# A change to a kernel

A Trainium2 kernel in raw Bass. Each change is traced through the code before it is run; then its result is given, and at the end why.

## The inputs

From the reference program:

~~~python
kernel_name = 'mk_recurrent_d1_jaxref_r8_47ee75'
~~~

The reference program's inputs, by name, type and shape:

~~~text
L0_attn_x: float32 [4, 512, 256]
L0_attn_log_decay: float32 [16]
L0_attn_Wq: float32 [256, 256]
L0_attn_Wk: float32 [256, 256]
L0_attn_Wv: float32 [256, 256]
L0_attn_Wo: float32 [256, 256]
L0_attn_Wg1: float32 [256, 16]
L0_attn_Wg2: float32 [16, 256]
L0_attn_norm_w: float32 [256]
L0_ffn_input2: float32 [256, 256]
L0_ffn_scale: float32 []
L0_ffn_scale1: float32 []
~~~

## The kernel

This version passes the check below. Parts that the changes do not touch are left out, as marked.

~~~python
from contextlib import ExitStack
import concourse.bass as bass
from concourse import mybir
F32 = mybir.dt.float32
F32R = mybir.dt.float32r
BF16 = mybir.dt.bfloat16
I32 = mybir.dt.int32
ALU = mybir.AluOpType
ACT = mybir.ActivationFunctionType
AX_X = mybir.AxisListType.X
P = 128
EPS = 1e-5
def layer_kernel(nc, x, log_decay, Wq, Wk, Wv, Wo, Wg1, Wg2, norm_w, W2, scale, scale1, out):
    B, N, D = x.shape
    H = log_decay.shape[0]
    E = D // H
    NB = N // P
    KH = D // P
    HH = H // KH
    C = P // 2
    GR = Wg1.shape[1]
    S = 2
    T = S * P
    W = KH * T
    PAIRS = B // S
    STEPS = PAIRS * NB
# ... lines 27 to 32 stand in the diff
    with ExitStack() as ctx:
        def sb(name, shape, dt=F32):
            return ctx.enter_context(nc.sbuf_tensor(name, shape, dt))
        def sem(name):
            return ctx.enter_context(nc.semaphore(name))
        x_sb = sb("x_sb", [P, B * NB, D])
        w_f32 = sb("w_f32", [P, 3, KH, D])
        w_hi = sb("w_hi", [P, 3, KH, D], F32R)
        w_lo = sb("w_lo", [P, 3, KH, D], F32R)
        wo_f32 = sb("wo_f32", [P, KH, D])
        wo_scaled = sb("wo_scaled", [P, KH, D])
        wo_hi = sb("wo_hi", [P, KH, D], F32R)
        wo_lo = sb("wo_lo", [P, KH, D], F32R)
# ... lines 46 to 48 left out
        wg1_b = sb("wg1_b", [P, KH, P], F32R)
        wg2_f32 = sb("wg2_f32", [P, D])
        wg2_hi = sb("wg2_hi", [P, D], F32R)
        minus_53 = sb("minus_53", [P, 1])
        minus_third = sb("minus_third", [P, 1])
# ... lines 54 to 60 stand in the diff
        w2_f32 = sb("w2_f32", [P, KH, D])
        w2_y = sb("w2_y", [P, KH, D])
        w2_m = sb("w2_m", [P, KH, D])
        w2_q = sb("w2_q", [P, KH, D], BF16)
        w2_over = sb("w2_over", [P, KH, D], BF16)
        w2_fp8 = sb("w2_fp8", [P, KH, D], BF16)
# ... lines 67 to 92 left out
        head_sum = sb("head_sum", [P, KH, P])
# ... lines 94 to 121 left out
        gate_tanh = sb("gate_tanh", [P, 2, 2, 4 * C])
        ffn_silu = sb("ffn_silu", [P, 3, S * D])
# ... lines 124 to 131 left out
        og = sb("og", [P, 2, 2, 4 * C])
        og_sq = sb("og_sq", [P, 2, 4 * C])
# ... lines 134 to 139 left out
        sg = sb("sg", [P, 2, S * D])
        y = sb("y", [P, 3, S, D])
        b_s = ctx.enter_context(nc.psum_tensor("b_s", [P, 1024], F32))
        b_o = ctx.enter_context(nc.psum_tensor("b_o", [P, 1024], F32))
        b_x = ctx.enter_context(nc.psum_tensor("b_x", [P, 512], F32))
        b_q = ctx.enter_context(nc.psum_tensor("b_q", [P, 512], F32))
        b_kv = ctx.enter_context(nc.psum_tensor("b_kv", [P, 1024], F32))
        b_k = b_kv[:, 0:512]
        b_v = b_kv[:, 512:1024]
        ps_score = [b_s[:, 0:512], b_s[:, 512:1024], b_o[:, 0:512], b_o[:, 512:1024]]
        ps_over = b_s[:, 0:W]
        ps_ffn = b_s[:, 0:512].rearrange("p (s n) -> p s n", s=S)
        ps_gate = b_s[:, 512:1024].rearrange("p (k t) -> p k t", k=KH)
        ps_o = b_o[:].rearrange("p (c z) -> p c z", c=2)[:, :, 0:256]
        ps_xT = b_x[:].rearrange("p (k t) -> p k t", k=KH)
        ps_sum, rs_var, rs_half, rs_err, rs_full, rs_pair = (b_x[:, m * C:m * C + C] for m in range(6))
        ps_rs = b_x[:].rearrange("p (k t) -> p k t", k=KH)
        ps_q = b_q[:].rearrange("p (k t) -> p k t", k=KH)
        ps_out = b_q[:].rearrange("p (s n) -> p s n", s=S)
        ps_ffn0 = b_q[:].rearrange("p (s n) -> p s n", s=S)
        ps_u = [b[:, 0:W // 2].rearrange("p (k s e) -> p k s e", k=KH, s=S) for b in (b_q, b_k)]
        ps_k = b_k[:].rearrange("p (s n) -> p s n", s=S)
        ps_kT = b_k[:].rearrange("p (k t) -> p k t", k=KH)
        ps_k0 = b_v[:].rearrange("p (s n) -> p s n", s=S)
        ps_v = b_v[:].rearrange("p (s n) -> p s n", s=S)
        ps_g1T = b_v[:, 0:T]
        ps_spread = b_v[:, 0:KH * P].rearrange("p (k t) -> p k t", k=KH)
        ps_u_last = b_x[:, W // 2:W].rearrange("p (k s e) -> p k s e", k=KH, s=S)
        ps_o_last = b_kv[:].rearrange("p (c z) -> p c z", c=2)[:, :, 0:256]
# ... lines 169 to 175 stand in the diff
        s_x = [sem(f"x_loaded_{n}") for n in range(4)]
        s_w = [sem(f"w{name}_loaded") for name in "qkv"]
        s_wg1 = sem("wg1_loaded")
        s_wg2 = sem("wg2_loaded")
        s_w2 = sem("w2_loaded")
        s_wo = sem("wo_loaded")
        s_ld = sem("log_decay_loaded")
        s_scale = [sem(f"scale{n}_loaded") for n in range(2)]
# ... lines 184 to 211 left out
        s_y4 = sem("e4_y_ready")
# ... lines 213 to 234 left out
        s_gate = sem("gate_tanh_ready")
        s_ffnps = sem("ffn_in_psum")
        s_ffn = sem("ffn_silu_ready")
        s_score = sem("scores_in_psum")
        s_probs = sem("probs_ready")
# ... lines 240 to 242 left out
        s_mid = sem("state_mid_ready")
        s_end = sem("state_end_ready")
        s_ownmid = sem("own_mid_ready")
        s_ownend = sem("own_end_ready")
        s_owncross = [[sem(f"own_cross_loaded_{p}_{n}") for n in range(2)] for p in range(PAIRS)]
# ... lines 248 to 258 stand in the diff
        s_on = sem("on_ready")
        s_onlast = sem("last_on_halves_ready")
        s_onhi = sem("on_hi_ready")
        s_onlo = sem("on_lo_ready")
        s_outps = sem("out_in_psum")
        s_sg = sem("sg_ready")
# ... lines 265 to 267 left out
        s_y = sem("y_ready")
        s_stored = [sem(f"y_stored_{n}") for n in range(2)]
        def need(eng, s, v):
            if v > 0:
                eng.wait_ge(s, v)
        def known(n):
            return 0 <= n < STEPS
# ... lines 275 to 278 left out
        def x_tiles(n):
            first = S * NB * pair(n) + pos(n)
            return slice(first, first + NB + 1, NB)
# ... lines 282 to 285 left out
        def masks(n):
            return 4 + 3 * n
# ... lines 288 to 291 left out
        def _(sp):
# ... lines 293 to 296 left out
            sp.dma_start(ld_row[:], log_decay.unsqueeze(0).broadcast_to([P, H])).then_inc(s_ld, 16)
            load_w(0, Wq)
            load_w(1, Wk)
            sp.dma_start(scales[:, 0:1], scale.unsqueeze(0).broadcast_to([P, 1])).then_inc(s_scale[0], 16)
# ... lines 301 to 306 left out
            sp.dma_start(scales[:, 1:2], scale1.unsqueeze(0).broadcast_to([P, 1])).then_inc(s_scale[1], 16)
# ... lines 308 to 313 left out
            for kk in range(KH):
                sp.dma_start(nw_col[:, kk:kk + 1], norm_w[kk * P:kk * P + P].unsqueeze(1)).then_inc(s_wo, 16)
# ... lines 316 to 327 left out
            def store(n):
                sp.wait_ge(s_y, n + 1)
# ... lines 330 to 349 left out
        def _(pool):
# ... lines 351 to 398 left out
            def add_x(n):
                pool.wait_ge(s_sg, n + 1)
                need(pool, s_stored[n % 2], 16 * (n // 2))
                g.tensor_tensor(y[:, n % 2], sg[:, n % 2].rearrange("p (s d) -> p s d", s=S), x_sb[:, x_tiles(n), :], ALU.add).then_inc(s_y, 1)
            def mask_copy(n):
                pool.wait_ge(s_copied, n)
                pool.wait_ge(s_ops, n)
                g.tensor_tensor(probs[:, 1], scores_copy[:].rearrange("p (s z) -> p s z", s=S),
                                decay_mask[:, 1].unsqueeze(1).broadcast_to([P, S, 4 * C]), ALU.mult).then_inc(s_poolprobs, 1)
# ... lines 408 to 416 left out
            g.memset(eps_col[:], EPS).then_inc(s_pool, 1)
# ... lines 418 to 423 left out
            g.affine_select(out=own_head[:], in_=ones_row[:], compare_op=ALU.is_ge, fill=0.0, base=0,
                            pattern=[[-E, HH]], channel_multiplier=1).then_inc(s_pool, 1)
            pool.wait_ge(s_pool, 8)
            g.affine_select(out=own_head[:], in_=own_head[:], compare_op=ALU.is_ge, fill=0.0, base=E - 1,
                            pattern=[[E, HH]], channel_multiplier=-1).then_inc(s_pool, 1)
            pool.wait_ge(s_pool, 9)
            g.tensor_scalar(lag[C:P], lag[C:P], float(C), 1.0, ALU.add, ALU.mult).then_inc(s_lag, 1)
            pool.wait_ge(s_lag, 1)
            g.tensor_scalar(pos_col[0:C], pos_col64[0:C], -float(C), 1.0, ALU.add, ALU.mult).then_inc(s_pool, 1)
            pool.wait_ge(s_pool, 10)
            g.tensor_scalar(pos_col[C:P], pos_col64[C:P], 1.0, 0.0, ALU.mult, ALU.add).then_inc(s_pool, 1)
            pool.wait_ge(s_pool, 11)
            g.memset(head_sum[:], 0.0).then_inc(s_pool, 1)
# ... lines 437 to 464 left out
            for n in range(1, STEPS - 1):
# ... lines 466 to 469 left out
                if n > 1:
                    add_x(n - 2)
# ... lines 472 to 476 left out
                own_state_end(n)
                decay_k(n + 1)
                if known(n + 3):
                    norm_factors(n + 3)
# ... lines 481 to 487 stand in the diff
            def normalise(n):
                u = n % 2
                act.wait_ge(s_shift, n + 1)
                need(act, s_xTps, n - 1)
                tiles = x_tiles(n)
                a.activation(xn[:, u, 0], x_sb[:, tiles.start, :], ACT.Identity, bias=shift[:, u, 0:1], scale=rstd[:, u, 0:1])
                a.activation(xn[:, u, 1], x_sb[:, tiles.start + NB, :], ACT.Identity, bias=shift[:, u, 1:2],
                             scale=rstd[:, u, 1:2]).then_inc(s_xn, 1)
            def high_xT(n):
                act.wait_ge(s_xTps, n + 1)
                need(act, s_vps, n - 1)
                a.activation(xT_hi[:, n % 2], ps_xT, ACT.Copy).then_inc(s_xThi, 1)
            def scale_y(n):
                act.wait_ge(s_xTlo, n + 1)
                need(act, s_e4sum, n - 1)
                a.activation(e4_y[:, n % 2].rearrange("p (k t) -> p k t", k=KH), ps_xT, ACT.Copy, scale=scales[:, 0:1]).then_inc(s_y4, 1)
# ... lines 504 to 507 left out
            def silu_q_parity(n):
                need(act, s_score, n - 1)
                for par in range(2):
                    a.activation(q_par[:, n % 2, par], ps_q, ACT.Silu, scale=head_parity[:, par:par + 1]).then_inc(s_qpar, 1)
            def find_over(n):
                act.wait_ge(s_e4q, n + 1)
                act.wait_ge(s_probs, masks(max(n, 1) - 1))
                need(act, s_ffn, n - 1)
                need(act, s_xqT, n)
                a.activation(ps_over, e4_q[:], ACT.Copy, scale=E4_OVER).then_inc(s_over, 1)
# ... lines 518 to 522 left out
            def silu_v(n):
                act.wait_ge(s_vps, n + 1)
                need(act, s_ops, n - 1)
                dst = v_par[:, n % 2].rearrange("p (q c) -> p q c", q=2)[:, :, 0:W].rearrange("p q (a b e) -> p q a b e", a=H, b=2)[:, :, :, 0, :]
                src = b_v[:].rearrange("p (a b e) -> p b a e", a=H, b=2)
                a.activation(dst, src, ACT.Silu).then_inc(s_v, 1)
            def high_g1(n):
                act.wait_ge(s_g1ps, n + 1)
                need(act, s_gateps, n)
                a.activation(g1T[:], ps_g1T, ACT.Copy).then_inc(s_g1hi, 1)
            def gate(n):
                act.wait_ge(s_gateps, n + 1)
                need(act, s_og, n - 1)
                dst = gate_tanh[:, n % 2].rearrange("p c (z t) -> p z c t", z=KH * S)
                src = ps_gate.rearrange("p k (s c t) -> p (k s) c t", s=S, c=2)
                a.activation(dst, src, ACT.Tanh, scale=0.5).then_inc(s_gate, 1)
            def silu_ffn(n):
                act.wait_ge(s_ffnps, 2 - n if n < 2 else n + 1)
                need(act, s_sg, n - 2)
                src = b_q[:] if n == 0 else ps_score[0]
                a.activation(ffn_silu[:, n % 3], src, ACT.Silu, scale=descale[:, 0:1]).then_inc(s_ffn, 1)
            def copy_kT(n):
                act.wait_ge(s_kTps, n + 1)
                need(act, s_score, n - 1)
                a.activation(kT[:, n % 2], ps_kT, ACT.Copy).then_inc(s_kT, 1)
            def copy_scores(n):
                act.wait_ge(s_score, n + 1)
                need(act, s_poolprobs, n - 1)
                a.activation(scores_copy[:], ps_score[1], ACT.Copy).then_inc(s_copied, 1)
            def square_o(n):
# ... lines 553 to 566 stand in the diff
                a.activation(on_hi[:], on[:, n % 2], ACT.Copy).then_inc(s_onhi, 1)
            def high_w(n):
                act.wait_ge(s_w[n], 16)
                a.activation(w_hi[:, n], w_f32[:, n], ACT.Copy).then_inc(s_whi[n], 1)
            act.wait_ge(s_pool, 4)
            a.activation(table_load[:, 0:1], eps_col[:, 0:1], ACT.Exp)
            for u in range(2):
                a.activation(v_par[:, u], eps_col[:, 0:1].broadcast_to([P, 2 * (W + E)]), ACT.Copy, scale=0.0).then_inc(s_vzero, 1)
            act.wait_ge(s_dvec, 1)
            for half in range(KH):
                a.activation(q_decay[:, half], pos_row[:].rearrange("p b c -> p (b c)"), ACT.Exp,
                             scale=ld_col[:, half:half + 1]).then_inc(s_actc, 1)
            a.activation(chunk_decay[:], ld_col[:], ACT.Exp, scale=float(C)).then_inc(s_actc, 1)
            a.activation(k_decay[:], k_logdecay[:], ACT.Exp).then_inc(s_actc, 1)
            act.wait_ge(s_shift, 1)
            a.activation(xn[:, 0, 0], x_sb[:, x_tiles(0).start, :], ACT.Identity, bias=shift[:, 0, 0:1], scale=rstd[:, 0, 0:1]).then_inc(s_xn, 1)
# ... lines 583 to 598 left out
            a.activation(w2_y[:], w2_f32[:], ACT.Copy, scale=scales[:, 1:2]).then_inc(s_w2q, 1)
# ... lines 600 to 605 left out
            a.activation(wg2_hi[:], wg2_f32[:], ACT.Copy).then_inc(s_g2w, 1)
# ... lines 607 to 617 left out
            a.activation(w2_over[:], w2_q[:], ACT.Copy, scale=E4_OVER).then_inc(s_w2q, 1)
# ... lines 619 to 628 left out
            for kk in range(KH):
                a.activation(wo_scaled[:, kk], wo_f32[:, kk], ACT.Copy, scale=nw_col[:, kk:kk + 1]).then_inc(s_woready, 1)
            for n in range(1, STEPS):
                nxt = known(n + 1)
                if known(n + 2):
                    normalise(n + 2)
                copy_scores(n)
                if nxt:
# ... lines 637 to 641 left out
                    if n == 1:
                        for kk in range(KH):
                            a.activation(wo_hi[:, kk], wo_f32[:, kk], ACT.Copy, scale=nw_col[:, kk:kk + 1]).then_inc(s_woready, 1)
# ... lines 645 to 648 left out
                if known(n + 2):
                    high_xT(n + 2)
                    scale_y(n + 2)
                if nxt:
                    copy_kT(n + 1)
                if nxt:
                    silu_ffn(n + 1)
                if n == STEPS - 2:
                    act.wait_ge(s_ffn, STEPS)
# ... lines 658 to 665 stand in the diff
            def stats(n):
                if n > 0:
                    dve.wait_ge(s_x[n] if n < PAIRS else s_x[2 + pair(n)], 16 if n < PAIRS else 32)
                tiles = x_tiles(n)
                for s in range(S):
# ... lines 671 to 682 left out
            def exponent(n):
                dve.wait_ge(s_y4, n + 1)
# ... lines 685 to 689 left out
            def put_nan(n):
                dve.wait_ge(s_over, n + 1)
                need(dve, s_ffnps, n - 1 if n != 2 else 2)
                v.scalar_tensor_tensor(out=xqT[:, n % 2].rearrange("p k t -> p (k t)"), in0=ps_over, scalar=0.0, in1=e4_q[:],
                                       op0=ALU.mult, op1=ALU.add).then_inc(s_xqT, 1)
# ... lines 695 to 697 left out
            def mask(n, r):
                dve.wait_ge(s_score, n + 1)
                need(dve, s_ops, n)
                v.tensor_tensor(probs[:, r], ps_score[r].rearrange("p (s z) -> p s z", s=S),
                                decay_mask[:, r].unsqueeze(1).broadcast_to([P, S, 4 * C]), ALU.mult).then_inc(s_probs, 1)
            def add_state_mid(n):
# ... lines 704 to 707 left out
                if pos(n) == 0:
                    v.tensor_copy(state_mid[:, p], u_ps[0]).then_inc(s_mid, 1)
                else:
                    dve.wait_ge(s_end, ends(n - PAIRS))
                    for half in range(KH):
                        st = v.scalar_tensor_tensor(out=state_mid[:, p, half], in0=state_end[:, p, half], scalar=chunk_decay[:, half:half + 1],
                                                    in1=u_ps[0][:, half], op0=ALU.mult, op1=ALU.add)
                    st.then_inc(s_mid, 1)
            def add_state_end(n):
# ... lines 717 to 719 left out
                dve.wait_ge(s_mid, mids(n))
                need(dve, s_ownend, n - PAIRS + 1)
                for half in range(KH):
                    st = v.scalar_tensor_tensor(out=state_end[:, p, half], in0=state_mid[:, p, half], scalar=chunk_decay[:, half:half + 1],
                                                in1=ps_u[1][:, half], op0=ALU.mult, op1=ALU.add)
                st.then_inc(s_end, 1)
            def gate_o(n):
                dve.wait_ge(s_ops, n + 1)
# ... lines 728 to 735 stand in the diff
                dve.wait_ge(s_rs, RS_STEPS * n + 1)
                v.tensor_scalar(og_rs[:].bitcast(I32), rs_var.bitcast(I32), -0.5, float(0x5F1FFFF9), ALU.mult, ALU.add).then_inc(s_rs, 1)
            def root_step(n):
                dve.wait_ge(s_rs, RS_STEPS * n + 2)
                v.scalar_tensor_tensor(out=rs_half, in0=og_rs[:], scalar=-0.703952253, in1=rs_var, op0=ALU.mult, op1=ALU.mult).then_inc(s_rs, 1)
                dve.wait_ge(s_rs, RS_STEPS * n + 3)
                v.tensor_tensor(rs_err, rs_half, og_rs[:], ALU.mult).then_inc(s_rs, 1)
                dve.wait_ge(s_rs, RS_STEPS * n + 4)
                v.scalar_tensor_tensor(out=og_rs[:], in0=rs_err, scalar=0.703952253 * 2.38924456, in1=og_rs[:],
                                       op0=ALU.add, op1=ALU.mult).then_inc(s_rs, 1)
            def root_cubic(n):
                dve.wait_ge(s_rs, RS_STEPS * n + 5)
                v.tensor_tensor(rs_half, rs_var, og_rs[:], ALU.mult).then_inc(s_rs, 1)
                dve.wait_ge(s_rs, RS_STEPS * n + 6)
                v.tensor_tensor(rs_err, rs_half, og_rs[:], ALU.mult).then_inc(s_rs, 1)
            def root_full(n):
                dve.wait_ge(s_rs, RS_STEPS * n + 8)
                v.scalar_tensor_tensor(out=rs_full, in0=rs_half, scalar=20.0 / 9.0, in1=og_rs[:], op0=ALU.add, op1=ALU.mult).then_inc(s_rs, 1)
            def root_pair(n):
                dve.wait_ge(s_rs, RS_STEPS * n + 9)
                v.tensor_copy(rs_hi[:], rs_full).then_inc(s_rs, 1)
                dve.wait_ge(s_rs, RS_STEPS * n + 10)
                v.scalar_tensor_tensor(out=rs_pair, in0=rs_hi[:].bitcast(F32), scalar=head_parity[:, 1:2], in1=rs_full,
# ... lines 759 to 761 left out
                v.tensor_tensor(rs_spread[:], rs_pair.unsqueeze(1).broadcast_to([P, 4, C]),
                                own_block[:].unsqueeze(2).broadcast_to([P, 4, C]), ALU.mult).then_inc(s_spread, 1)
            def head_norm(n):
                dve.wait_ge(s_rsps, n + 1)
                dve.wait_ge(s_og, n + 1)
# ... lines 767 to 795 stand in the diff
                                ps_rs_last[s].rearrange("p (k c t) -> p k c t", k=KH, c=2), ALU.mult).then_inc(s_onlast, 1)
            def product_last(s):
                n = STEPS - 1
                dve.wait_ge(s_outps, n * S + s + 1)
                dve.wait_ge(s_ffn, n + 1)
                cols = slice(s * D, s * D + D)
                v.tensor_tensor(ps_prod_last[s], ps_last[s], ffn_silu[:, n % 3, cols], ALU.mult).then_inc(s_lastsg, 1)
            def add_x_last(s):
                n = STEPS - 1
                dve.wait_ge(s_lastsg, s + 1)
                v.tensor_tensor(y[:, 2, s], ps_prod_last[s], x_sb[:, x_tiles(n).start + NB * s, :], ALU.add).then_inc(s_lasty, 1)
            def product(n):
# ... lines 808 to 814 stand in the diff
            dve.wait_ge(s_pool, 9)
            v.tensor_reduce(head_parity[:, 0:1], own_head[:].rearrange("p (a b) -> p a b", b=2)[:, :, 0], AX_X, ALU.add).then_inc(s_hpar, 1)
            v.tensor_tensor(own_block[:], own_head[:].rearrange("p (a b) -> p a b", b=2)[:, :, 0],
                            own_head[:].rearrange("p (a b) -> p a b", b=2)[:, :, 1], ALU.add)
            v.tensor_tensor(own_quad[:], own_head[:, 0:4], own_head[:, 4:8], ALU.add)
            dve.wait_ge(s_hpar, 1)
            v.tensor_scalar(head_parity[:, 1:2], head_parity[:, 0:1], -1.0, 1.0, ALU.mult, ALU.add).then_inc(s_hpar, 1)
            stats(0)
            dve.wait_ge(s_mv, 1)
            v.tensor_scalar(var_eps[:], mean_var[:, 0, :, 1], EPS, None, ALU.add).then_inc(s_ve, 1)
# ... lines 825 to 829 left out
            v.tensor_reduce(ld_col[:], ld_own[:], AX_X, ALU.add)
# ... lines 831 to 838 left out
            for half in range(KH):
                hs = v.tensor_scalar(head_sum[:, half].rearrange("p (j z) -> p j z", j=8)[:, :, half * HH:half * HH + HH],
                                     own_head[:].unsqueeze(1).broadcast_to([P, 8, HH]), 0.5, None, ALU.mult)
# ... lines 842 to 845 left out
            v.tensor_scalar(xn[:, 0, 1], x_sb[:, x_tiles(0).start + NB, :], rstd[:, 0, 1:2], shift[:, 0, 1:2], ALU.mult, ALU.add).then_inc(s_xnfirst, 1)
            low_w(0)
            dve.wait_ge(s_dvec, 2)
            v.tensor_tensor(lag_logdecay[:], lag_clamped[:].unsqueeze(1).broadcast_to([P, H, C]),
                            ld_units[:].unsqueeze(2).broadcast_to([P, H, C]), ALU.mult).then_inc(s_laglog, 1)
# ... lines 851 to 855 left out
            v.tensor_tensor(decay_mask[:].rearrange("p r (i c) -> p (r i) c", i=4), lag_decay[:],
                            not_ahead[:].unsqueeze(1).broadcast_to([P, H, C]), ALU.mult).then_inc(s_decay, 1)
# ... lines 858 to 863 left out
            for w in (wg1_a, wg1_b):
                v.tensor_copy(w[:, :, g1_cols].rearrange("p k (r z) -> p k r z", r=3)[:, :, :, 0:GR],
                              wg1_f32[:].unsqueeze(2).broadcast_to([P, KH, 3, GR])).then_inc(s_g1w, 1)
# ... lines 867 to 880 left out
            v.scalar_tensor_tensor(out=wg2_stack[:], in0=wg2_hi[:].bitcast(F32), scalar=minus_third[:, 0:1], in1=wg2_f32[:],
                                   op0=ALU.mult, op1=ALU.add).then_inc(s_g2w, 1)
# ... lines 883 to 887 left out
            v.tensor_tensor(w2_m[:], w2_y[:], w2_f32[:], ALU.add).then_inc(s_w2sum, 1)
# ... lines 889 to 892 left out
            v.scalar_tensor_tensor(out=w2_q[:], in0=w2_f32[:], scalar=-1.0, in1=w2_m[:], op0=ALU.mult, op1=ALU.add).then_inc(s_w2q, 1)
            low_g1(1)
            v.reciprocal(inv_scales[:], scales[:]).then_inc(s_dvec, 1)
# ... lines 896 to 898 left out
            v.scalar_tensor_tensor(out=w2_fp8[:], in0=w2_over[:], scalar=0.0, in1=w2_q[:], op0=ALU.mult, op1=ALU.add).then_inc(s_w2q, 1)
# ... lines 900 to 906 left out
            v.tensor_scalar(own_first[:], own_block[:], head_parity[:, 0:1], None, ALU.mult).then_inc(s_ownfirst, 1)
            exponent(2)
            magic(2)
            for n in range(1, STEPS - 1):
# ... lines 911 to 923 left out
                if known(n + 3):
                    stats(n + 3)
                if known(n + 2):
                    low_xT(n + 2)
                gate_o(n)
                if known(n + 2):
                    exponent(n + 2)
                    magic(n + 2)
                    product(n - 1)
            n = STEPS - 1
# ... lines 934 to 947 stand in the diff
                product_last(s)
                add_x_last(s)
        @block.tensor
        def _(pe):
            t = nc.tensor
            def transpose_x(n):
# ... lines 954 to 956 left out
                if n == 1:
                    pe.wait_ge(s_y4, 1)
                need(pe, s_on, n - 2)
                if n == 2:
                    pe.wait_ge(s_y4, 2)
                for s in range(S):
                    for kk in range(KH):
                        mm = t.transpose(ps_xT[:, kk, s * P:s * P + P], xn[:, n % 2, s, kk * P:kk * P + P], ident[:])
                mm.then_inc(s_xTps, 1)
            def project_q(n):
                u = n % 2
                pe.wait_ge(s_xThi, n + 1)
                need(pe, s_sg, n - 2)
                need(pe, s_q, n)
                if n == 2:
                    pe.wait_ge(s_ffn, 2)
# ... lines 973 to 978 left out
                for half in range(KH):
                    for kk in range(KH):
                        mm = t.matmul(ps_q[:, half], w_hi[:, 0, kk, half * P:half * P + P], xT_lo[:, u, kk],
                                      start=False, stop=(kk == KH - 1), skip_group_check=True)
                mm.then_inc(s_qps, 1)
            def project_nat(n, s, dst, w):
# ... lines 985 to 989 left out
                for kk in range(KH):
                    mm = t.matmul(dst[:, s], xT_lo[:, u, kk, tok], w_hi[:, w, kk], start=False, stop=(kk == KH - 1), skip_group_check=True)
                return mm
            def project_k(n, s):
                if s == 0:
                    need(pe, s_kT, n)
                mm = project_nat(n, s, ps_k if n > 0 else ps_k0, 1)
                if s == S - 1:
                    mm.then_inc(s_kps, 1)
            def project_v(n, s):
                if s == 0 and n > 0:
                    pe.wait_ge(s_g1lo, n + 1 if n > 1 else 1)
                mm = project_nat(n, s, ps_v, 2)
                if s == S - 1:
                    mm.then_inc(s_vps, 1)
            def project_g1(n):
# ... lines 1006 to 1011 left out
                for kk in range(KH):
                    mm = t.matmul(ps_g1T, wg1_b[:, kk], xT_lo[:, u, kk], start=False, stop=(kk == KH - 1))
                mm.then_inc(s_g1ps, 1)
            def gate(n):
                pe.wait_ge(s_g1lo, n + 1)
                if n < 2:
                    pe.wait_ge(s_probs, masks(0))
# ... lines 1019 to 1021 left out
                for half in range(KH):
                    mm = t.matmul(ps_gate[:, half], wg2_stack[:, half * P:half * P + P], g1T[:], start=(half == 0), stop=True, skip_group_check=True)
                mm.then_inc(s_gateps, 1)
            def ffn(n):
# ... lines 1026 to 1033 left out
                dst = ps_ffn0 if n == 0 else ps_ffn
                for s in range(S):
                    for kk in range(KH):
                        mm = t.matmul(dst[:, s], xqT[:, n % 2, kk, s * P:s * P + P], w2_fp8[:, kk],
                                      start=(s == 0 and kk == 0), stop=(kk == KH - 1), skip_group_check=True)
                mm.then_inc(s_ffnps, 1)
            def transpose_k(n):
                pe.wait_ge(s_k, n + 1)
                need(pe, s_end, min(n, STEPS - PAIRS))
                for s in range(S):
                    for kk in range(KH):
                        mm = t.transpose(ps_kT[:, kk, s * P:s * P + P], k_nat[:, s, kk * P:kk * P + P], ident[:])
                mm.then_inc(s_kTps, 1)
            def scores(n):
# ... lines 1048 to 1054 left out
                for s in range(S):
                    for half in range(KH):
                        for c in range(2):
                            for r in range(4):
                                rows = slice(32 * r, 32 * r + 32)
                                tok = slice(s * P + c * C, s * P + c * C + C)
                                cols = slice((s * KH + half) * 2 * C, (s * KH + half + 1) * 2 * C)
                                mm = t.matmul(ps_score[r][c * C:c * C + C, cols], kT[rows, u, half, tok],
                                              q_par[rows, u, :, half, tok], start=True, stop=True, skip_group_check=True)
                mm.then_inc(s_score, 1)
            def state_steps(n):
# ... lines 1066 to 1072 left out
                else:
                    pe.wait_ge(s_on, n - 1)
                u_ps = ps_u if known(n + 1) else [ps_u_last]
                for half in range(KH):
                    for s in range(S):
                        for quad in range(2):
                            for c in range(2 if pos(n) < NB - 1 else 1):
# ... lines 1080 to 1082 left out
                                mm = t.matmul(u_ps[c][C * quad:C * quad + C, half, s], kd[rows, u, s, half * P + C * quad:half * P + C * quad + C],
                                              heads[:, first:first + 2, :, 0:E], start=True, stop=True, skip_group_check=True)
                mm.then_inc(s_u, 1)
            def from_state(n):
                u = n % 2
                last = n == STEPS - 1
                dst = ps_o_last if last else ps_o
# ... lines 1090 to 1096 left out
                for half in range(KH):
                    for s in range(S):
                        z = (half * S + s) * C
                        for c in (1, 0) if pos(n) > 0 else (1,):
                            for quad in range(2):
                                cols = slice(C * quad, C * quad + C)
                                rows = cols if c == 1 else slice(C - C * quad, P - C * quad)
                                st = own_cross[rows, (pos(n) - 1) % 2, pair(n), half, s] if c == 0 else own_mid[rows, u, half, s]
                                qs = qd_cross[rows, u, half, s] if c == 0 else qd[rows, u, half, s * P + C:s * P + P]
                                t.matmul(dst[cols, c, z:z + C], st, qs, start=(last and half == 0 and s == 0), stop=False,
                                         skip_group_check=True)
            def from_chunk(n, half, s):
                u = n % 2
                last = n == STEPS - 1
                dst = ps_o_last if last else ps_o
                if half == 0 and s == 0:
                    pe.wait_ge(s_probs, masks(n))
                    need(pe, s_poolprobs, n)
                    pe.wait_ge(s_v, n + 1)
                for par in range(2):
                    for r in range(4):
                        for c in range(2):
                            rows = slice(c * C, c * C + C)
                            z = (half * S + s) * C
                            i = (half * 2 + par) * C
                            blk = par * W + (s * HH + half * 4 + r) * 2 * E
                            mm = t.matmul(dst[32 * r:32 * r + 32, c, z:z + C], v_par[rows, u, blk:blk + 2 * E],
                                          probs[rows, r, s, i:i + C],
                                          start=(half == 0 and s == 0 and par == 0 and not last),
                                          stop=(par == 1), skip_group_check=True)
                if half == KH - 1 and s == S - 1:
# ... lines 1128 to 1148 stand in the diff
                dst = ps_rs_last2 if n == STEPS - 2 else ps_rs
                for half in range(KH):
                    mm = t.matmul(dst[:, half], head_spread[:, half], rs_spread[:].rearrange("p j t -> p (j t)"),
# ... lines 1152 to 1158 stand in the diff
                mm.then_inc(s_rsps, 1)
            def project_o(n, s):
                if n == STEPS - 1:
                    pe.wait_ge(s_onlast, s + 1)
                elif s == 0:
                    pe.wait_ge(s_on, n + 1)
                    if known(n + 2):
                        pe.wait_ge(s_mid, mids(n + 1))
                        pe.wait_ge(s_end, ends(n + 1))
                    elif n == STEPS - 2:
                        pe.wait_ge(s_probs, masks(STEPS - 1))
                dst = ps_out[:, s] if n < STEPS - 2 else ps_out_last2[:, s] if n < STEPS - 1 else ps_last[s]
                if n < STEPS - 2:
                    tok = slice(s * P, s * P + P)
                    pe.wait_ge(s_onhi, n + 1)
                    pe.wait_ge(s_woready, 4)
                    for kk in range(KH):
                        t.matmul(dst, on_hi[:, kk, tok], wo_hi[:, kk], start=(kk == 0 and s == 0), stop=False, skip_group_check=True)
                    pe.wait_ge(s_wolo, 1)
                    for kk in range(KH):
                        t.matmul(dst, on_hi[:, kk, tok], wo_lo[:, kk], start=False, stop=False, skip_group_check=True)
                    pe.wait_ge(s_onlo, n + 1)
                    for kk in range(KH):
                        mm = t.matmul(dst, on_lo[:, kk, tok], wo_hi[:, kk], start=False, stop=(kk == KH - 1), skip_group_check=True)
                    mm.then_inc(s_outps, 1)
                    return
                for kk in range(KH):
                    mm = t.matmul(dst, on[:, n % 2, kk, s * P:s * P + P], wo_scaled[:, kk], start=(kk == 0 and (s == 0 or n == STEPS - 1)),
                                  stop=(kk == KH - 1), skip_group_check=True)
                mm.then_inc(s_outps, 1)
            def keep_warm(count, dst):
                for _ in range(count):
                    t.matmul(dst[:, 0:P], ident[:], ident[:], start=True, stop=True)
# ... lines 1192 to 1203 left out
            for half in range(KH):
                for kk in range(KH):
                    mm = t.matmul(ps_kT[:, half], w_hi[:, 1, kk, half * P:half * P + P], xT_lo[:, 0, kk],
                                  start=False, stop=(kk == KH - 1), skip_group_check=True)
            mm.then_inc(s_kTps, 1)
# ... lines 1209 to 1239 left out
            for half in range(KH):
                mm = t.transpose(ps_spread[:, half], head_sum[:, half], ident[:])
            mm.then_inc(s_pec, 1)
            for n in range(1, STEPS - 1):
                scores(n)
                head_sums(n - 1)
# ... lines 1246 to 1252 left out
                state_steps(n)
                from_chunk(n, 0, 0)
                gate(n + 1)
                if known(n + 2):
                    transpose_x(n + 2)
# ... lines 1258 to 1264 stand in the diff
                if not known(n + 2):
                    state_steps(n + 1)
                else:
                    project_o(n - 1, 1)
# ... lines 1269 to 1274 stand in the diff
            from_chunk(n, 0, 1)
# ... lines 1276 to 1286 stand in the diff
            for s in range(S):
                project_o(n, s)
_INS = ['L0_attn_x', 'L0_attn_log_decay', 'L0_attn_Wq', 'L0_attn_Wk', 'L0_attn_Wv', 'L0_attn_Wo', 'L0_attn_Wg1',
        'L0_attn_Wg2', 'L0_attn_norm_w', 'L0_ffn_input2', 'L0_ffn_scale', 'L0_ffn_scale1']
_OUTS = [((4, 512, 256), 'float32')]
# ... lines 1292 to 1310 left out
~~~

## The check

Each version is built for the chip and then run in the instruction-level simulator with its race detector on. The run must end, and the outputs must be finite and agree with the reference within bounds. A version can fail by a data race, a semaphore race, a deadlock, NaN or inf, wrong values, a read of memory that it has not written, or a refusal by the build. The simulator fills memory that was never written with NaN and refuses most reads of bytes that still belong to an earlier tile. The race detector takes semaphore waits and drains, with what follows from them, as order. Queue order serves between TensorE's matmuls and transposes, except in the row-tile case below; on another engine it does not order a compute instruction's write after an earlier compute instruction's read, whatever the distance. It also counts as data races, when nothing orders them, two engines on one PSUM bank and 32-partition quadrant, reads included; two matmuls from different row tiles of one tiling mode into one bank and quadrant; and two Pool instructions in which different Q7 cores both read or both write the same 16 partitions, the cores being counted from each operand's start partition. A wait on an engine's compute instruction covers its earlier compute instructions. Most reads of SBUF or PSUM bytes last written under another tensor's name are refused, padding included.

## Change 1, to the kernel above

~~~diff
--- before.py
+++ after.py
@@ -27,6 +27,7 @@
     RS_STEPS = 11
     assert (P, NB, KH, HH, E, GR, PAIRS) == (128, 4, 2, 8, 16, 16, 2)
     ROOT_SCALE = 0.75 ** (2.0 / 3.0)
+    SQ_LAST = 2.0 ** -30
     E4_MIN = 2.0 ** -6
     E4_MAGIC = 1.5 * 2.0 ** 20
     E4_OVER = (2.0 ** 127) / 232.0
@@ -54,7 +55,10 @@
         root_eps = sb("root_eps", [P, 2])
         root_var = sb("root_var", [P, 2, C])
         root_sqrt = sb("root_sqrt", [P, 2, C])
-        root_inv = sb("root_inv", [P, 2, C])
+        root_inv = sb("root_inv", [P, C])
+        root_square = sb("root_square", [P, C])
+        root_num = sb("root_num", [P, C])
+        out_copy = sb("out_copy", [P, S * D])
         own_first = sb("own_first", [P, 4])
         rs_blocks = sb("rs_blocks", [P, 2, 4, C])
         wg2_stack = sb("wg2_stack", [P, D], F32R)
@@ -169,7 +173,7 @@
         ps_out_last2 = b_o[:, 0:512].rearrange("p (s n) -> p s n", s=S)
         ps_rs_last = [b_x[:, 0:T], b_o[:, 512:512 + T]]
         ps_rs_last2 = b_o[:, 512:1024].rearrange("p (k t) -> p k t", k=KH)
-        ps_sum_last = b_s[:, 0:C]
+        ps_sum_last, root_y = (b_s[:, m * C:m * C + C] for m in range(2))
         ps_prod_last = [b_kv[:, 0:D], b_kv[:, 512:512 + D]]
         ps_last = [b_s[:, 0:D], b_s[:, 512:512 + D]]
         s_xfirst = [sem(f"first_x_loaded_{s}") for s in range(S)]
@@ -248,11 +252,17 @@
         s_qdcross = [sem(f"qd_cross_loaded_{n}") for n in range(2)]
         s_ops = sem("o_in_psum")
         s_og = sem("og_ready")
+        s_oglast = sem("last_og_halves_ready")
         s_sq = sem("og_sq_ready")
+        s_sqlast = sem("last_og_sq_halves_ready")
         s_sum = sem("head_sums_in_psum")
         s_rs = sem("og_rs_steps")
         s_sqrt = sem("last_square_roots_ready")
         s_lastrs = sem("last_rs_steps")
+        s_rootsq = sem("last_root_square_ready")
+        s_rootnum = sem("last_root_numerator_ready")
+        s_lastspread = sem("last_rs_blocks_ready")
+        s_outcopied = sem("out_of_second_last_step_copied")
         s_ownfirst = sem("own_first_ready")
         s_spread = sem("rs_spread_ready")
         s_rsps = sem("rs_in_psum")
@@ -481,7 +491,17 @@
             own_state_mid(STEPS - 1)
             mask_copy(STEPS - 1)
             add_x(STEPS - 3)
-            add_x(STEPS - 2)
+            pool.wait_ge(s_sqrt, 3)
+            g.tensor_tensor(root_square[:], root_sqrt[:, 1], root_sqrt[:, 1], ALU.mult).then_inc(s_rootsq, 1)
+            pool.wait_ge(s_rootsq, 1)
+            pool.wait_ge(s_sqrt, 4)
+            g.tensor_tensor(root_num[:], root_square[:], root_var[:, 1], ALU.add).then_inc(s_rootnum, 1)
+            n = STEPS - 2
+            pool.wait_ge(s_outcopied, 1)
+            pool.wait_ge(s_ffn, n + 1)
+            pool.wait_ge(s_y, n)
+            g.tensor_tensor(sg[:, n % 2], out_copy[:], ffn_silu[:, n % 3], ALU.mult).then_inc(s_sg, 1)
+            add_x(n)
         @block.scalar
         def _(act):
             a = nc.scalar
@@ -553,14 +573,27 @@
                 act.wait_ge(s_og, n + 1)
                 need(act, s_sum, n)
                 a.activation(og_sq[:], og[:, n % 2], ACT.Square).then_inc(s_sq, 1)
+            def square_o_last(half):
+                n = STEPS - 1
+                act.wait_ge(s_oglast, half + 1)
+                act.wait_ge(s_sum, n)
+                cols = slice(half * P, half * P + P)
+                a.activation(og_sq[:, :, cols], og[:, n % 2, :, cols], ACT.Square, scale=SQ_LAST).then_inc(s_sqlast, 1)
             def square_w(n):
                 act.wait_ge(s_rs, RS_STEPS * n + 7)
                 a.activation(rs_half, rs_err, ACT.Square, bias=minus_53[:, 0:1]).then_inc(s_rs, 1)
             def square_root(n):
                 act.wait_ge(s_sum, n + 1)
-                src = ps_sum if n < STEPS - 1 else ps_sum_last
-                a.activation(root_sqrt[:, n % 2], src, ACT.Sqrt, bias=root_eps[:, 0:1], scale=ROOT_SCALE * 2.0 / E).then_inc(s_sqrt, 1)
-                a.activation(root_var[:, n % 2], src, ACT.Identity, bias=root_eps[:, 1:2], scale=2.0 / E).then_inc(s_sqrt, 1)
+                a.activation(root_sqrt[:, n % 2], ps_sum, ACT.Sqrt, bias=root_eps[:, 0:1], scale=ROOT_SCALE * 2.0 / E).then_inc(s_sqrt, 1)
+                a.activation(root_var[:, n % 2], ps_sum, ACT.Identity, bias=root_eps[:, 1:2], scale=2.0 / E).then_inc(s_sqrt, 1)
+            def square_root_last(n):
+                act.wait_ge(s_sum, n + 1)
+                a.activation(root_sqrt[:, n % 2], ps_sum_last, ACT.Sqrt, bias=root_eps[:, 1:2], scale=2.0 / E / SQ_LAST ** 2).then_inc(s_sqrt, 1)
+                act.wait_ge(s_lastrs, 5)
+                a.activation(root_var[:, n % 2], ps_sum_last, ACT.Identity, bias=root_eps[:, 1:2], scale=2.0 / E / SQ_LAST ** 2).then_inc(s_sqrt, 1)
+            def copy_out(n):
+                act.wait_ge(s_outps, S * (n + 1))
+                a.activation(out_copy[:].rearrange("p (s n) -> p s n", s=S), ps_out_last2, ACT.Copy).then_inc(s_outcopied, 1)
             def high_on(n):
                 act.wait_ge(s_on, n + 1)
                 need(act, s_outps, S * n)
@@ -658,8 +691,12 @@
                     a.activation(table_load[:, 0:1], eps_col[:, 0:1], ACT.Sqrt)
                 if not nxt:
                     square_root(n - 1)
-                square_o(n)
-            square_root(STEPS - 1)
+                if nxt:
+                    square_o(n)
+            for half in range(KH):
+                square_o_last(half)
+            square_root_last(STEPS - 1)
+            copy_out(STEPS - 2)
         @block.vector
         def _(dve):
             v = nc.vector
@@ -728,8 +765,17 @@
                 dve.wait_ge(s_gate, n + 1)
                 need(dve, s_sq, n)
                 need(dve, s_on, n - 1)
-                v.scalar_tensor_tensor(out=og[:, n % 2], in0=gate_tanh[:, n % 2], scalar=1.0, in1=ps_o if n < STEPS - 1 else ps_o_last,
+                v.scalar_tensor_tensor(out=og[:, n % 2], in0=gate_tanh[:, n % 2], scalar=1.0, in1=ps_o,
                                        op0=ALU.add, op1=ALU.mult).then_inc(s_og, 1)
+            def gate_o_last(half):
+                n = STEPS - 1
+                dve.wait_ge(s_ops, n + 1)
+                dve.wait_ge(s_gate, n + 1)
+                dve.wait_ge(s_sq, n)
+                dve.wait_ge(s_on, n - 1)
+                cols = slice(half * P, half * P + P)
+                v.scalar_tensor_tensor(out=og[:, n % 2, :, cols], in0=gate_tanh[:, n % 2, :, cols], scalar=1.0, in1=ps_o_last[:, :, cols],
+                                       op0=ALU.add, op1=ALU.mult).then_inc(s_oglast, 1)
             def root_seed(n):
                 dve.wait_ge(s_sum, n + 1)
                 v.tensor_scalar(rs_var, ps_sum if n < STEPS - 1 else ps_sum_last, 2.0 / E, 4.0 * EPS, ALU.mult, ALU.add).then_inc(s_rs, 1)
@@ -767,29 +813,43 @@
                 need(dve, s_outps, S * (n - 1))
                 v.tensor_tensor(on[:, n % 2].rearrange("p k (s c t) -> p (k s) c t", s=S, c=2), og[:, n % 2].rearrange("p c (z t) -> p z c t", z=KH * S),
                                 (ps_rs_last2 if n == STEPS - 2 else ps_rs).rearrange("p k (s c t) -> p (k s) c t", s=S, c=2), ALU.mult).then_inc(s_on, 1)
-            def root_last(n):
+            def root_second_last(n):
                 u = n % 2
-                k = 4 * (n - (STEPS - 2))
-                dve.wait_ge(s_sqrt, 2 * (n - (STEPS - 2)) + 1)
-                v.reciprocal(root_inv[:, u], root_sqrt[:, u]).then_inc(s_lastrs, 1)
-                dve.wait_ge(s_sqrt, 2 * (n - (STEPS - 2)) + 2)
-                dve.wait_ge(s_lastrs, k + 1)
-                v.tensor_tensor(rs_half, root_var[:, u], root_inv[:, u], ALU.mult).then_inc(s_lastrs, 1)
-                dve.wait_ge(s_lastrs, k + 2)
-                v.tensor_tensor(rs_err, rs_half, root_inv[:, u], ALU.mult).then_inc(s_lastrs, 1)
-                dve.wait_ge(s_lastrs, k + 3)
-                v.scalar_tensor_tensor(out=rs_full, in0=rs_err, scalar=-3.0 / ROOT_SCALE, in1=root_inv[:, u],
+                dve.wait_ge(s_sqrt, 1)
+                v.reciprocal(root_inv[:], root_sqrt[:, u]).then_inc(s_lastrs, 1)
+                dve.wait_ge(s_sqrt, 2)
+                dve.wait_ge(s_lastrs, 1)
+                v.tensor_tensor(rs_half, root_var[:, u], root_inv[:], ALU.mult).then_inc(s_lastrs, 1)
+                dve.wait_ge(s_lastrs, 2)
+                v.tensor_tensor(rs_err, rs_half, root_inv[:], ALU.mult).then_inc(s_lastrs, 1)
+                dve.wait_ge(s_lastrs, 3)
+                v.scalar_tensor_tensor(out=rs_full, in0=rs_err, scalar=-3.0 / ROOT_SCALE, in1=root_inv[:],
                                        op0=ALU.add, op1=ALU.mult).then_inc(s_lastrs, 1)
-            def root_blocks(n):
-                u = n % 2
-                dve.wait_ge(s_lastrs, 4 * (n - (STEPS - 2)) + 4)
+                dve.wait_ge(s_lastrs, 4)
                 dve.wait_ge(s_ownfirst, 1)
                 v.tensor_tensor(rs_blocks[:, u], rs_full.unsqueeze(1).broadcast_to([P, 4, C]),
                                 own_first[:].unsqueeze(2).broadcast_to([P, 4, C]), ALU.mult).then_inc(s_spread, 1)
+            def root_last(n):
+                u = n % 2
+                dve.wait_ge(s_sqrt, 3)
+                v.scalar_tensor_tensor(out=rs_half, in0=ps_sum_last, scalar=2.0 * E * EPS * SQ_LAST ** 2, in1=root_sqrt[:, u],
+                                       op0=ALU.add, op1=ALU.mult).then_inc(s_lastrs, 1)
+                dve.wait_ge(s_lastrs, 5)
+                v.reciprocal(rs_err, rs_half).then_inc(s_lastrs, 1)
+                dve.wait_ge(s_lastrs, 6)
+                dve.wait_ge(s_rootnum, 1)
+                v.scalar_tensor_tensor(out=root_y, in0=root_num[:], scalar=-(2.0 * E / 3.0) * SQ_LAST ** 2, in1=rs_err,
+                                       op0=ALU.mult, op1=ALU.mult).then_inc(s_lastrs, 1)
+            def root_blocks_last(s):
+                u = (STEPS - 1) % 2
+                blocks = slice(2 * s, 2 * s + 2)
+                dve.wait_ge(s_lastrs, 7)
+                v.tensor_tensor(rs_blocks[:, u, blocks], root_y.unsqueeze(1).broadcast_to([P, 2, C]),
+                                own_first[:, blocks].unsqueeze(2).broadcast_to([P, 2, C]), ALU.mult).then_inc(s_lastspread, 1)
             def head_norm_last(s):
                 n = STEPS - 1
                 dve.wait_ge(s_rsps, n + s + 1)
-                dve.wait_ge(s_og, n + 1)
+                dve.wait_ge(s_oglast, KH)
                 dve.wait_ge(s_outps, S * (n - 1))
                 v.tensor_tensor(on[:, n % 2].rearrange("p k (s c t) -> p s k c t", s=S, c=2)[:, s],
                                 og[:, n % 2].rearrange("p c (k s t) -> p s k c t", k=KH, s=S)[:, s],
@@ -808,7 +868,7 @@
                 dve.wait_ge(s_outps, S * (n + 1))
                 dve.wait_ge(s_ffn, max(n + 1, 2))
                 need(dve, s_y, n - 1)
-                v.tensor_tensor(sg[:, n % 2], b_q[:] if n < STEPS - 2 else b_o[:, 0:512], ffn_silu[:, n % 3], ALU.mult).then_inc(s_sg, 1)
+                v.tensor_tensor(sg[:, n % 2], b_q[:], ffn_silu[:, n % 3], ALU.mult).then_inc(s_sg, 1)
             def low_w(n):
                 dve.wait_ge(s_whi[n], 1)
                 v.tensor_tensor(w_lo[:, n], w_f32[:, n], w_hi[:, n].bitcast(F32), ALU.subtract).then_inc(s_wlo, 1)
@@ -934,14 +994,14 @@
             add_state_mid(n)
             for r in (2, 3, 0):
                 mask(n, r)
-            root_last(n - 1)
-            root_blocks(n - 1)
-            gate_o(n)
+            root_second_last(n - 1)
             product(n - 2)
+            for half in range(KH):
+                gate_o_last(half)
             head_norm(n - 1)
             root_last(n)
-            root_blocks(n)
-            product(n - 1)
+            for s in range(S):
+                root_blocks_last(s)
             for s in range(S):
                 head_norm_last(s)
             for s in range(S):
@@ -1128,21 +1188,27 @@
                     mm.then_inc(s_ops, 1)
             def head_sums(n):
                 pe.wait_ge(s_sq, n + 1)
-                if n < STEPS - 1:
-                    pe.wait_ge(s_y4, min(n + 3, STEPS))
-                    need(pe, s_on, n)
-                    if n == STEPS - 2:
-                        pe.wait_ge(s_mid, STEPS)
-                else:
-                    pe.wait_ge(s_probs, masks(STEPS - 1))
-                dst = ps_sum if n < STEPS - 1 else ps_sum_last
+                pe.wait_ge(s_y4, min(n + 3, STEPS))
+                need(pe, s_on, n)
+                if n == STEPS - 2:
+                    pe.wait_ge(s_mid, STEPS)
                 for half in range(KH):
                     for s in range(S):
-                        for c in range(2):
-                            j = 2 * s + c
-                            z = (half * S + s) * C
-                            mm = t.matmul(dst[32 * j:32 * j + 32], head_sum[:, half, 0:32], og_sq[:, c, z:z + C],
-                                          start=(half == 0), stop=(half == KH - 1), skip_group_check=True)
+                        mm = sums_of(ps_sum, half, s)
+                mm.then_inc(s_sum, 1)
+            def sums_of(dst, half, s):
+                for c in range(2):
+                    j = 2 * s + c
+                    z = (half * S + s) * C
+                    mm = t.matmul(dst[32 * j:32 * j + 32], head_sum[:, half, 0:32], og_sq[:, c, z:z + C],
+                                  start=(half == 0), stop=(half == KH - 1), skip_group_check=True)
+                return mm
+            def head_sums_last():
+                pe.wait_ge(s_probs, masks(STEPS - 1))
+                for half in range(KH):
+                    pe.wait_ge(s_sqlast, half + 1)
+                    for s in range(S):
+                        mm = sums_of(ps_sum_last, half, s)
                 mm.then_inc(s_sum, 1)
             def spread_rs(n):
                 pe.wait_ge(s_spread, n + 1)
@@ -1152,7 +1218,8 @@
                                   start=(half == 0), stop=True, skip_group_check=True)
                 mm.then_inc(s_rsps, 1)
             def spread_blocks(n, dst, blocks):
-                pe.wait_ge(s_spread, n + 1)
+                if n == STEPS - 2:
+                    pe.wait_ge(s_spread, n + 1)
                 for half in range(KH):
                     mm = t.matmul(dst[:, half], head_spread[:, half].bitcast(F32), rs_blocks[:, n % 2, blocks].rearrange("p j t -> p (j t)"),
                                   start=(half == 0), stop=True, skip_group_check=True)
@@ -1258,7 +1325,8 @@
                 from_chunk(n, 0, 1)
                 from_chunk(n, 1, 0)
                 transpose_k(n + 1)
-                project_o(n - 1, 0)
+                if known(n + 2):
+                    project_o(n - 1, 0)
                 ffn(n + 1)
                 from_state(n)
                 from_chunk(n, 1, 1)
@@ -1269,6 +1337,7 @@
             n = STEPS - 1
             scores(n)
             head_sums(n - 1)
+            project_o(n - 2, 0)
             from_state(n)
             project_o(n - 2, 1)
             from_chunk(n, 0, 0)
@@ -1276,11 +1345,11 @@
             from_chunk(n, 1, 0)
             from_chunk(n, 1, 1)
             spread_blocks(n - 1, ps_rs_last2, slice(0, 4))
-            head_sums(n)
+            head_sums_last()
             project_o(n - 1, 0)
             project_o(n - 1, 1)
-            keep_warm(2, b_k)
             for s in range(S):
+                pe.wait_ge(s_lastspread, s + 1)
                 if s == 1:
                     pe.wait_ge(s_on, n)
                 spread_blocks(n, ps_rs_last[s].rearrange("p (k t) -> p k t", k=KH), slice(2 * s, 2 * s + 2))
~~~

### Trace

1. The hunks in order.
 - The constant `SQ_LAST = 2**-30` is added.
 - `root_inv` shrinks to [P, C]; `root_square`, `root_num` [P, C] and `out_copy` [P, 512] are new.
 - `root_y = b_s[:, 64:128]` sits beside `ps_sum_last = b_s[:, 0:64]`.
 - Seven semaphores are added: `s_oglast`, `s_sqlast`, `s_rootsq`, `s_rootnum`, `s_lastspread`, `s_outcopied`, and a split use of `s_lastrs`/`s_sqrt` goes with them (six new names in fact).
 - Pool gains two root operations and the product of step 6.
 - ACT gains `square_o_last`, `square_root_last` and `copy_out`.
 - DVE splits the last gate, root and block steps, moves `product(5)` ahead of the gate, and drops `product(6)`.
 - PE gets `sums_of` and `head_sums_last`, delays `project_o(5, 0)`, removes `keep_warm`, and waits `s_lastspread`.

2. Sizes: STEPS is 8, so the last n is 7 (u=1) and the second last is 6 (u=0). SBUF grows by 2048 + 512 - 256 = 2304 bytes per partition. The total cannot be formed and the growth is small.

3. Is the delayed `project_o(5, 0)` missing when something needs it? In the loop, `known(n + 2)` holds for n=1..5, so only n=6 skips it. It now stands after `scores(7)` and `head_sums(6)`. Printed waits before that point ask for `s_outps` 10 at most: `high_on(5)` 10, `head_norm(5)` 8. `silu_ffn(7)` needs `s_sg` 5, given by `product(4)` in the loop. Nothing printed needs 11 before `product(5)` needs 12.

4. Does b_q survive? `project_o(5, 0)` starts the bank with kk=0, s=0, and s=1 uses start=False. Between them stands only `from_state(7)`, writing `ps_o_last` in b_kv. `state_steps(7)` uses `ps_u_last` in b_x. The bits and data of b_q stay as needed.

5. Which PE instructions lost the waits of that call? They are `ffn(7)`, `from_state(6)`, `from_chunk(6,1,1)`, `state_steps(7)`, `scores(7)` and `head_sums(6)`. `state_steps(7)` has `pe.wait_ge(s_on, n - 1)`, i.e. 6, so `head_norm(5)` is done with b_x. `ffn(7)` writes b_s bank 0, whose mask read of step 6 is covered by `s_probs >= masks(6)` in `from_chunk(6,0,0)`. The wait on `s_mid` protects b_q and still precedes its write. `transpose_k(7)` already waits `s_end` 6 for b_k. `scores` and parts of `from_state` have waits in lines left out; no printed line shows a dependence on the moved ones.

6. DVE order: masks, `root_second_last(6)`, `product(5)`, two gates, `head_norm(6)`, `root_last(7)`. Can `product(5)` block PE? It needs `project_o(5, 1)`, after `from_state(7)`, which wants nothing printed from the last gate. `need(dve, s_y, 4)` is `add_x(3)`, done in Pool's n=5 trip. This opens.

7. `root_second_last`: `s_lastrs` goes 1..4. The first b_x write, `rs_half`, follows `dve.wait_ge(s_sqrt, 2)`, so both ACT reads of `ps_sum` are over. PE is then in b_q or b_kv. `s_spread` reaches 7, and `spread_blocks(6)` waits 7 before writing b_o bank 1. Mask 3 read that bank earlier on DVE and is covered.

8. Last gate: half 0 takes columns 0..127, half 1 takes 128..255. `sums_of` reads z = (half*2+s)*64, giving 0, 64 then 128, 192, so each half matches its `s_sqlast` value. The write of `og[:, 1]` has `s_on` 6 (reader `head_norm(5)`) and `s_sq` 7 (reader `square_o(5)`). `og_sq` is rewritten after `s_sum` 7, so `head_sums(6)` has read it. `s_oglast` 2 guards `head_norm_last`. No printed wait still wants `s_og` or `s_sq` at 8.

9. `head_sums_last` writes b_s bank 0 after `masks(7)` = 25. Each j has its own quadrant, started at half 0 and added at half 1, K=128 throughout. All 128 partitions of `ps_sum_last` are written before the `s_sum` 8 increment.

10. Do ACT and DVE meet in b_s bank 0? ACT Sqrt gives `s_sqrt` 3. DVE reads `ps_sum_last` after 3 and gives `s_lastrs` 5. ACT Identity waits 5 and gives `s_sqrt` 4. Pool's `root_num` waits 4 and gives `s_rootnum`, and DVE writes `root_y` only after that. In the middle DVE's reciprocal lives in b_x. The accesses are strictly alternated, with no cycle: Pool is past `add_x(5)`, fed by `product(5)` earlier on DVE.

11. Operand legality: `rs_half` takes one PSUM input plus `root_sqrt` in SBUF; the reciprocal has one; `root_y` takes `root_num` in SBUF and `rs_err`; the block step has `root_y` and `own_first`. The PSUM page allows one tensor input from PSUM per VectorE instruction, and all keep to it with fp32 outputs. The Pool operations touch SBUF only, through `out_copy`.

12. Is the arithmetic equal? Let v = (2/E)ps + 4 EPS; the old result is (v r² - 3/R) r with r = 1/√(Rv), R^1.5 = 0.75, i.e. -8/3 · v^-½. New: `rs_half` = SQ²(ps + 2E·EPS)s = SQ²(E/2)v s. `root_y` = -(2E/3)SQ²(s²+v)/`rs_half` = -(4/3)(s²+v)/(v s), which is -8/3 · v^-½ at s=√v, with second-order error. This takes `root_eps[:, 1]` as 4 EPS, as its use in `root_var` implies; its write is left out. The 2^-60 factor leaves the EPS term near 3e-22, well inside fp32.

13. PE tail: `project_o(6)` writes b_o bank 0 (`s_outps` 13, 14). `spread_blocks(7)` for s=0 writes b_x[0:256], over `rs_half` and `rs_err`, after `s_lastspread` 1, which covers their last read. For s=1 it writes b_o bank 1 after `s_on` 7. DVE's second block step reads b_s meanwhile. `s_rsps` becomes 8 and 9 as `head_norm_last` asks.

14. `copy_out` reads b_o bank 0 after `s_outps` 14; PE and DVE then use bank 1, b_x, b_s or b_kv. `project_o(7,0)` overwrites b_s bank 0 after `s_onlast` 1, which follows the root chain including ACT's read through `s_rootnum`. Disjoint.

15. Pool product of step 6: it waits `s_outcopied`, `s_ffn` 7 and `s_y` 6, so `sg[:, 0]` is free of `add_x(4)`. `s_sg` now has two incrementers, but Pool waited for 6 in `add_x(5)`, so 7 can only be its own. `add_x(6)` waits 7, and its `y[:, 0]` store wait of 48 is unchanged. `ffn_silu[:, 0]` has no later writer. The dropped `keep_warm` leaves no output behind.

16. No fault found. The riskiest new access is DVE's `root_y` write into the bank ACT also reads, closed by `dve.wait_ge(s_rootnum, 1)`. Next is the moved `project_o(5, 0)`, where unprinted waits leave some doubt. The forecast is a pass.

Verdict before the run: it passes the check (chance of passing: 86 in 100).

### Result

The version passed the check. It also gave the right result on a Trainium2 chip.

## Why change 1 passed

A near version failed with a data race:

~~~text
PsumBankConflict: PSUM bank conflict (core 0): Activation READ(b_s) and the earlier DVE WRITE(b_s) both use PSUM bank 0, partitions 0-31, and nothing orders them: the earlier instruction is DVE instruction #254 and engine Activation is only synchronized with DVE instructions through #253.
Prior Instruction I-1452 : DVE Reciprocal wait:S[last_rs_steps]>=5 out=[dt.float32@b_s_set+128:[[1024, 128], [1, 64]]] in=[dt.float32@b_s_set+64:[[1024, 128], [1, 64]]]  update:S[last_rs_steps]++1
[cut]
~~~

From that version to this one:

~~~diff
--- before.py
+++ after.py
@@ -174,5 +174,5 @@
         ps_rs_last = [b_x[:, 0:T], b_o[:, 512:512 + T]]
         ps_rs_last2 = b_o[:, 512:1024].rearrange("p (k t) -> p k t", k=KH)
-        ps_sum_last, root_den, root_inv_den, root_y = (b_s[:, m * C:m * C + C] for m in range(4))
+        ps_sum_last, root_y = (b_s[:, m * C:m * C + C] for m in range(2))
         ps_prod_last = [b_kv[:, 0:D], b_kv[:, 512:512 + D]]
         ps_last = [b_s[:, 0:D], b_s[:, 512:512 + D]]
@@ -833,11 +833,11 @@
                 u = n % 2
                 dve.wait_ge(s_sqrt, 3)
-                v.scalar_tensor_tensor(out=root_den, in0=ps_sum_last, scalar=2.0 * E * EPS * SQ_LAST ** 2, in1=root_sqrt[:, u],
+                v.scalar_tensor_tensor(out=rs_half, in0=ps_sum_last, scalar=2.0 * E * EPS * SQ_LAST ** 2, in1=root_sqrt[:, u],
                                        op0=ALU.add, op1=ALU.mult).then_inc(s_lastrs, 1)
                 dve.wait_ge(s_lastrs, 5)
-                v.reciprocal(root_inv_den, root_den).then_inc(s_lastrs, 1)
+                v.reciprocal(rs_err, rs_half).then_inc(s_lastrs, 1)
                 dve.wait_ge(s_lastrs, 6)
                 dve.wait_ge(s_rootnum, 1)
-                v.scalar_tensor_tensor(out=root_y, in0=root_num[:], scalar=-(2.0 * E / 3.0) * SQ_LAST ** 2, in1=root_inv_den,
+                v.scalar_tensor_tensor(out=root_y, in0=root_num[:], scalar=-(2.0 * E / 3.0) * SQ_LAST ** 2, in1=rs_err,
                                        op0=ALU.mult, op1=ALU.mult).then_inc(s_lastrs, 1)
             def root_blocks_last(s):
~~~

The last root step shares `b_s` bank 0 between ACT and DVE. ACT's Sqrt raises `s_sqrt` to 3. DVE then reads `ps_sum_last` and raises `s_lastrs` to 5, which releases ACT's Identity to read `ps_sum_last` again. From 5 on, nothing orders DVE's next instruction against that read, so that instruction must stay out of bank 0 of `b_s`. The line that keeps this is `v.reciprocal(rs_err, rs_half)`, whose two operands lie in `b_x`. DVE next comes back to `b_s` for `root_y`, after `dve.wait_ge(s_rootnum, 1)`. Pool raises that semaphore after waiting for `s_sqrt` 4, so the Identity is over.

The near version's reciprocal read `root_den` and wrote `root_inv_den`, both in `b_s` bank 0. Its message names a Reciprocal waiting on `last_rs_steps` at least 5 and writing `b_s` at byte 128·4 of the row (element offset 128), DVE #254, with ACT synchronized only through #253. Likely #253 is the `root_den` step and the ACT read is the Identity.

The rule is the check's, named by the message: two engines on one bank and quadrant need an order. The PSUM page agrees and measures the collision as a chip error. In `b_x`, ACT's reads of `ps_sum` end by `s_sqrt` 2, and PE's `spread_blocks` for the last step waits for `s_lastspread`.

The trace in hindsight. Step 10 decided it. It walked `s_sqrt` 3, `s_lastrs` 5, `s_sqrt` 4 and `s_rootnum`, and noted that "In the middle DVE's reciprocal lives in b_x", which is exactly what separates this version from the near one. Step 16 names only the `root_y` write as the riskiest access; the near run shows the reciprocal's placement mattered equally.

Step 1 is false in "Seven semaphores are added": the diff adds six, and `s_lastrs` and `s_sqrt` existed before; the same line half corrects itself.

Step 5 rested partly on left-out waits in `scores` and `from_state`, and step 12 on the left-out write of `root_eps[:, 1]`. The pass settles both for the simulator; the chip run gave the right result separately.

To carry over. When a wait releases another engine to read a PSUM bank midway through a chain, check where the very next instruction of the releasing engine reads and writes: disjoint columns of that bank do not help, and it needs another bank or quadrant, or a wait for the reader.
